# A change to a kernel

A Trainium2 kernel in raw Bass. Each change is traced through the code before it is run; then its result is given, and at the end why.

## The inputs

From the reference program:

~~~python
kernel_name = 'mk_xattn_ffn_d1_seqx_r4_9196b7'
~~~

The reference program's inputs, by name, type and shape:

~~~text
x: float32 [4, 512, 512]
ctx_1024: float32 [4, 512, 256]
L0_xattn_in_proj_w: float32 [512, 256]
L0_xattn_conv_w: float32 [512, 1, 4]
L0_xattn_conv_b: float32 [512]
L0_xattn_x_proj_w: float32 [48, 512]
L0_xattn_dt_proj_w: float32 [512, 16]
L0_xattn_dt_proj_b: float32 [512]
L0_xattn_A_log: float32 [512, 16]
L0_xattn_D: float32 [512]
L0_ffn_gate_w: float32 [16, 512]
L0_ffn_w_gate_up: float32 [16, 512, 704]
L0_ffn_w_down: float32 [16, 352, 512]
L0_ffn_shared_gate_up: float32 [512, 1408]
L0_ffn_shared_down: float32 [704, 512]
~~~

## The kernel

This version passes the check below. Parts that the changes do not touch are left out, as marked.

~~~python
import concourse.bass as bass
from concourse import mybir
from contextlib import ExitStack
F32 = mybir.dt.float32
I32 = mybir.dt.int32
U32 = mybir.dt.uint32
F32R = mybir.dt.float32r
ALU = mybir.AluOpType
ACT = mybir.ActivationFunctionType
AX = mybir.AxisListType
P = 128
B, L = 4, 512
DM, H = 256, 512
DT, NE = H // P, 16
NS, RK = 16, 16
NX = RK + 2 * NS
I = 352
IT = [(0, 128), (128, 128), (256, 96)]
KH = H // P
T = B * L
NT = T // P
TB = L // P
K = 2
UNITS = T * K // P + NE - 1
# ... lines 25 to 27 left out
GRP = 4
NG = NS // GRP
STEPS = DT * NS
RING_H, RING_G = 3, 8
# ... lines 32 to 48 left out
def sums_before(i, n):
    full = DT - 1
    slots = i * NS if not paired(i) else full * NS + (i - full) * (NS - len(PAIRED))
    return slots + n - sum(first_of_pair(i, m) for m in range(n))
def program(nc, x, ctxT, inT, convw, convb, xpT, dtT, dtb, alog, dskip, gateT, wgu, wdn, sgu, sdn, out):
    bc_d = nc.dram_tensor("bc_scratch", [B, 2 * NS, L], F32, kind="Internal").ap()
    u_d = nc.dram_tensor("u_scratch", [B, P, DT, L], F32, kind="Internal").ap()
    dt_d = nc.dram_tensor("dt_scratch", [B, P, DT, L], F32, kind="Internal").ap()
    sz_d = nc.dram_tensor("silu_z_scratch", [T, H], F32, kind="Internal").ap()
    x1_d = nc.dram_tensor("x1_scratch", [T, H], F32, kind="Internal").ap()
    xn_d = nc.dram_tensor("xn_scratch", [T + SPARE, H], F32, kind="Internal").ap()
    def batch_rows(t, b):
        return t[bass.ds(b * L, L), :].rearrange("(t p) h -> p t h", p=P)
    with ExitStack() as stack:
        def sb(name, shape, dt=F32):
            return stack.enter_context(nc.sbuf_tensor(name, shape, dt))
        def sem(name):
            return stack.enter_context(nc.semaphore(name))
        bank = [stack.enter_context(nc.psum_tensor(f"bank{i}", [P, 512], F32)) for i in range(8)]
        XIN, XDB, DTP = bank[0:2], bank[2], bank[4:8]
        HS, Y, GU, YO, TP = bank[0:3], bank[3], bank[4:6], bank[6], bank[7]
        G, U = GU
# ... lines 71 to 81 left out
        c_alog = sb("c_alog", [P, DT, NS])
        c_a = sb("c_a", [P, DT, NS])
        c_d = sb("c_d", [P, DT])
        c_gate = sb("c_gate", [P, KH, NE])
        ws_gu = sb("ws_gu", [P, KH, 4 * I])
        ws_dn = sb("ws_dn", [P, 2, 3, H])
        logits = sb("logits", [P, NT + 1, NE])
        halves = sb("halves", [P, TB])
        pre = ExitStack()
        def psb(name, shape, dt=F32):
            return pre.enter_context(nc.sbuf_tensor(name, shape, dt))
        p_ctx = psb("p_ctx", [P, 2, L])
        p_in = psb("p_in", [P, 2, H])
        p_xp = psb("p_xp", [P, DT, NX])
        p_dtw = psb("p_dtw", [RK, H])
        p_acc = psb("p_acc", [P, DT, L])
        p_u = psb("p_u", [P, DT, L])
        p_xd = psb("p_xd", [NX, L])
        p_abs = psb("p_abs", [P, 2, L])
        p_e = psb("p_e", [P, DT, L])
        p_relu = psb("p_relu", [P, DT, L])
        p_ln = psb("p_ln", [P, DT, L])
        p_ser = psb("p_ser", [P, DT, L])
        p_mask = psb("p_mask", [P, DT, L], I32)
        p_dt = psb("p_dt", [P, DT, L])
        p_x = psb("p_x", [P, TB, H])
        p_sz = psb("p_sz", [P, TB, H])
        p_st = psb("p_st", [P, TB, 6])
        p_mv = psb("p_mv", [P, TB, 2])
        p_ve = psb("p_ve", [P, TB])
        p_rs = psb("p_rs", [P, TB])
        p_nm = psb("p_nm", [P, TB])
        pre.close()
        scan = ExitStack()
# ... lines 116 to 123 stand in the diff
        e_y = sb("e_y", [P, 2, H])
# ... lines 125 to 131 stand in the diff
        f_ve = sb("f_ve", [P, TB])
        f_rs = sb("f_rs", [P, TB])
        f_nm = sb("f_nm", [P, TB])
        f_xn = sb("f_xn", [P, 2, H])
        f_xnT = sb("f_xnT", [P, TB, H])
        f_sg = sb("f_sg", [P, 2, I])
        f_h = sb("f_h", [P, 2, I])
        f_hT = sb("f_hT", [P, 2, 3, P])
        slots = ExitStack()
        def msb(name, shape, dt=F32):
            return slots.enter_context(nc.sbuf_tensor(name, shape, dt))
        m_u = msb("m_u", [P, 2, L])
        m_dt = msb("m_dt", [P, 2, L])
        m_w = msb("m_w", [P, 1, L])
        m_x = msb("m_x", [P, 2, TB, P])
        m_sz = msb("m_sz", [P, 2, L])
        m_y = msb("m_y", [P, L])
        slots.close()
        r_mx = sb("r_mx", [P, NT])
        r_e = sb("r_e", [P, NT, NE])
        r_sum = sb("r_sum", [P, NT])
        r_inv = sb("r_inv", [P, NT])
        r_s = sb("r_s", [P, NT, NE])
        r_top = sb("r_top", [P, NT, 8])
        r_ix = sb("r_ix", [P, NT, 8], U32)
        r_ixf = sb("r_ixf", [P, NT, K])
        r_m = sb("r_m", [P, K, NT, NE])
        r_ms = sb("r_ms", [P, NT, NE])
        r_tot = sb("r_tot", [P, NE, NT])
        r_res = sb("r_res", [P, NE, NT])
        r_inc = sb("r_inc", [P, NE, NT])
        r_cmp = sb("r_cmp", [P, NE, NT])
        r_nt = sb("r_nt", [P, NE])
        r_end = sb("r_end", [P, NE])
        r_base = sb("r_base", [P, NE])
        r_pos = sb("r_pos", [P, NT, NE])
        r_mp = sb("r_mp", [P, K, NT, NE])
        r_p = sb("r_p", [P, K, NT])
        r_pi = sb("r_pi", [P, K, NT], I32)
        r_qi = sb("r_qi", [P, K, NT], I32)
        r_ri = sb("r_ri", [P, K, NT], I32)
        r_q = sb("r_q", [P, K, NT])
        r_r = sb("r_r", [P, K, NT])
        r_tok = sb("r_tok", [P, K, NT])
        r_w = sb("r_w", [P, K, NT])
        t_exp = sb("t_exp", [P, UNITS + 1])
        t_expi = sb("t_expi", [P, UNITS + 1], I32)
        t_end = sb("t_end", [P, NE], I32)
        t_tok = sb("t_tok", [P, UNITS + 2], I32)
        t_w = sb("t_w", [P, UNITS + 1])
        e_sg = sb("e_sg", [P, I])
        e_h = sb("e_h", [P, 3 * P])
        beyond = sb("beyond", [P, BEYOND])
        both = ExitStack()
        bcs = both.enter_context(nc.sbuf_tensor("bcs", [P, 2, NS, L], F32))
        Bs, Cs = bcs[:, 0], bcs[:, 1]
        both.close()
        flat = dbu[:, :, :].rearrange("p n l -> p (n l)")
        r_ohr = flat[:, 0:K * NT * P].rearrange("p (c j) -> p c j", j=P)
        o = K * NT * P
        r_rhs = flat[:, o:o + K * NT * 2 * UNITS].rearrange("p (c v u) -> p c v u", v=2, u=UNITS)
        r_ohq = gs[:, :, :].rearrange("p n l -> p (n l)")[:, 0:K * NT * UNITS].rearrange("p (c u) -> p c u", u=UNITS)
# ... lines 194 to 204 stand in the diff
            z_var z_rstd z_norm sz_ready sz_stored a_exp a_ready pool_step tap_done zstat_done soft_done dummy_ready
            u0_loaded u1_loaded d0_loaded d1_loaded x0_loaded x1_loaded s0_loaded s1_loaded
            b0_loaded b1_loaded b2_loaded b3_loaded c0_loaded c1_loaded c2_loaded c3_loaded
            w_ready dbu_ready exp_done scan_done g_ready pair_ready ymm_done y_taken yT_ready x1_ready x1_stored
# ... lines 209 to 215 stand in the diff
        (const_loaded, weights_loaded, ctx_loaded, z_loaded, consts_made, tables_made,
         xin_ready, acc_ready, conv_done, u_ready, u_stored, xd_ready, xd_copied, bc_stored,
         dtp_ready, dtp_free, abs_done, e_ready, ln_ready, ser_ready, dt_ready, dt_stored,
         z_var, z_rstd, z_norm, sz_ready, sz_stored, a_exp, a_ready, pool_step, tap_done, zstat_done, soft_done,
         dummy_ready) = [s[n] for n in names[:34]]
        u_loaded = [s["u0_loaded"], s["u1_loaded"]]
        d_loaded = [s["d0_loaded"], s["d1_loaded"]]
        x_loaded = [s["x0_loaded"], s["x1_loaded"]]
        s_loaded = [s["s0_loaded"], s["s1_loaded"]]
        b_loaded = [s[f"b{q}_loaded"] for q in range(NG)]
        c_loaded = [s[f"c{q}_loaded"] for q in range(NG)]
        at = names.index("w_ready")
        (w_ready, dbu_ready, exp_done, scan_done, g_ready, pair_ready, ymm_done, y_taken, yT_ready, x1_ready, x1_stored,
         xt0_loaded, xt1_loaded, xt2_loaded, xt3_loaded, var_ready, rstd_ready, norm_ready, xn_ready, xn0_stored, xn1_stored, xnT_ready, xnT_copied, lg_ready,
         lg_copied, gate_ready, up_ready, sg_ready, h_ready, hT_ready, hT_copied, down_ready, down_added,
         out_stored, trash_stored, rt_max, rt_exp, rt_mask, rt_rank, rt_oh, rt_table,
# ... lines 232 to 239 stand in the diff
        (ex_ready, exT_copied, eg_ready, eu_ready, esg_ready, eh_ready, ehT_ready, ehT_copied,
         ey_ready, ey_taken, scattered, gated_done, tstat_done, route_step, idx_step, waits_passed) = [s[n] for n in names[at:at + 16]]
        block = stack.enter_context(nc.Block())
        def held(eng):
            eng.sem_inc(waits_passed)
        def from_one(eng, count):
            eng.sem_inc(count, 1)
        def pre_finished(eng):
            for stored in (u_stored, bc_stored, dt_stored, sz_stored):
                eng.wait_ge(stored, 1 + 16 * B)
        @block.sync
        def _(sp):
            for count in (u_stored, sz_stored, bc_stored, dt_stored, out_stored, xn0_stored, xn1_stored):
                from_one(sp, count)
            for dst, src in ((p_in[:], inT.rearrange("(t p) n -> p t n", p=P)), (c_conv[:], convw), (c_convb[:], convb),
                             (p_xp[:], xpT.rearrange("(t p) n -> p t n", p=P)), (p_dtw[:], dtT), (c_dtb[:], dtb),
                             (c_alog[:], alog), (c_d[:], dskip), (c_gate[:], gateT.rearrange("(t p) n -> p t n", p=P))):
                sp.dma_start(dst, src).then_inc(const_loaded, 16)
            def load_ctx(b):
                sp.dma_start(p_ctx[:], ctxT[bass.ds(b, 1)].rearrange("a (t p) l -> p (a t) l", p=P)).then_inc(ctx_loaded, 16)
            def load_x(b):
                sp.dma_start(p_x[:], batch_rows(x, b)).then_inc(z_loaded, 16)
            def dt_store(b):
                sp.wait_ge(dt_ready, 1 + b * DT + DT)
                sp.dma_start(dt_d[bass.ds(b, 1)].rearrange("a p t l -> p (a t) l"), p_dt[:]).then_inc(dt_stored, 16)
            def step(b, last=False):
# ... lines 266 to 269 left out
                sp.dma_start(u_d[bass.ds(b, 1)].rearrange("a p t l -> p (a t) l"), p_u[:]).then_inc(u_stored, 16)
# ... lines 271 to 275 left out
                sp.dma_start(bc_d[bass.ds(b, 1)].rearrange("a n l -> (a n) l"), p_xd[RK:NX, :]).then_inc(bc_stored, 16)
            def load_bc(b, g, which):
                dst, row, done = ((Bs, 0, b_loaded), (Cs, NS, c_loaded))[which]
                src = bc_d[bass.ds(b, 1), row + g * GRP:row + (g + 1) * GRP, :].rearrange("a n l -> a (n l)")
                sp.dma_start(dst[:, g * GRP:(g + 1) * GRP, :].rearrange("p n l -> p (n l)"),
                             src.to_broadcast([P, GRP * L])).then_inc(done[g], 16)
# ... lines 282 to 284 left out
            for c in range(2):
                for t, (r, n) in enumerate(IT):
                    sp.dma_start(ws_dn[0:n, c, t, :], sdn[c * I + r:c * I + r + n, :]).then_inc(weights_loaded, 16)
# ... lines 288 to 291 left out
            with sp.Fori(1, B - 1) as b:
# ... lines 293 to 299 left out
            def load_dtu(b, q):
                par = q % 2
                sp.dma_start(m_dt[:, par, :], dt_d[bass.ds(b, 1), :, q, :].rearrange("a p l -> p (a l)")).then_inc(d_loaded[par], 16)
                sp.dma_start(m_u[:, par, :], u_d[bass.ds(b, 1), :, q, :].rearrange("a p l -> p (a l)")).then_inc(u_loaded[par], 16)
            def load_xsz(b, q):
                par = q % 2
                sp.dma_start(m_x[:, par], batch_rows(x, b)[:, :, q * P:(q + 1) * P]).then_inc(x_loaded[par], 16)
                sp.dma_start(m_sz[:, par], sz_d[bass.ds(b * L + q * P, P), :]).then_inc(s_loaded[par], 16)
# ... lines 308 to 315 left out
            def x1_store(b, q, i):
                sp.wait_ge(x1_ready, i + 1)
                held(sp)
                sp.dma_start(batch_rows(x1_d, b)[:, :, q * P:(q + 1) * P], m_x[:, q % 2]).then_inc(x1_stored, 16)
            def xt_load(j, jb):
                sp.wait_ge(x1_stored, jb * 16 * DT + 16 * DT)
                sp.dma_start(xt[:, j[1], :], x1_d[bass.ds(j[0] * P, P), :]).then_inc(xt_loaded[j[1]], 16)
            def xn_store(j):
                sp.wait_ge(xn_ready, j[0] + 1)
                sp.dma_start(xn_d[bass.ds(j[0] * P + SPARE, P), :], f_xn[:, j[1] % 2, :]).then_inc(xn_stored[j[1] % 2], 16)
            def out_store(f):
                sp.wait_ge(down_added, 1 + f[0] + 1)
                sp.dma_start(out[bass.ds(f[0] * P, P), :], xt[:, (f[1] + 2) % 4, :]).then_inc(out_stored, 16)
            def slot(b, q, rows, last=False):
# ... lines 330 to 335 left out
                if more:
                    sp.wait_ge(y_taken, i)
                    held(sp)
# ... lines 339 to 345 left out
                if more:
                    sp.wait_ge(x1_stored, i * 16)
                    held(sp)
                    load_xsz(nb, nq)
                if rows:
                    sp.wait_ge(out_stored, 1 + j[0] * 16)
                    held(sp)
                    if q == 0:
                        xt_load(j, b - 1)
                    if q < TB - 1:
                        xt_load((j[0] + 1, q + 1), b - 1)
                if new_bc:
                    for g in range(NG):
                        sp.wait_ge(g_ready, i * NS + g * GRP + GRP)
                        load_bc(b + 1, g, 1)
                        if rows and g == 2:
                            out_store(j)
                            xn_store(j)
                elif rows:
                    out_store(j)
                    xn_store(j)
            for q in range(DT):
                slot(0, q, False)
            with sp.Fori(1, B - 1) as b:
                for q in range(DT):
                    slot(b, q, True)
            for q in range(DT):
# ... lines 373 to 381 stand in the diff
            for q in range(2):
                xt_load((first + q, q), B - 1)
            out_store((first, 0))
            sp.wait_ge(out_stored, 1 + (first + 1) * 16)
            xt_load((first + 2, 2), B - 1)
            xn_store((first, 0))
            out_store((first + 1, 1))
            sp.wait_ge(out_stored, 1 + (first + 2) * 16)
# ... lines 390 to 411 stand in the diff
        @block.tensor
        def _(pe):
            mm = nc.tensor.matmul
            for count in (xin_ready, xnT_ready, hT_ready, down_ready, eu_ready, ey_ready):
                from_one(pe, count)
            pe.wait_ge(const_loaded, 16 * 9)
            pe.wait_ge(consts_made, 6)
            def project(b):
                pe.wait_ge(ctx_loaded, b * 16 + 16)
                for q in range(DT):
                    pe.wait_ge(conv_done, b * DT + q + 1)
                    for t in range(2):
                        last = mm(XIN[q % 2][:], p_in[:, t, q * P:(q + 1) * P], p_ctx[:, t, :], start=t == 0, stop=t == 1)
                    last.then_inc(xin_ready, 1)
                pe.wait_ge(xd_copied, 1 + b)
                for q in range(DT):
                    pe.wait_ge(u_ready, b * DT + q + 1)
                    last = mm(XDB[0:NX, :], p_xp[:, q, :], p_u[:, q, :], start=q == 0, stop=q == DT - 1)
                last.then_inc(xd_ready, 1)
                pe.wait_ge(xd_copied, 1 + b + 1)
                for q in range(DT):
                    if not isinstance(b, int):
                        pe.wait_ge(dtp_free, (b - 1) * DT + q + 1)
                    mm(DTP[q][:], p_dtw[:, q * P:(q + 1) * P], p_xd[0:RK, :], start=True, stop=True).then_inc(dtp_ready, 1)
            project(0)
            with pe.Fori(1, B) as b:
# ... lines 438 to 441 left out
            def y_sum(b, q, n):
                i, k = b * DT + q, q * NS + n
# ... lines 444 to 449 left out
                else:
                    pe.wait_ge(g_ready, i * NS + n + 1)
                mm(Y[:], ident[:], gs[:, k % RING_G, :], start=n == 0, stop=n == NS - 1).then_inc(ymm_done, 1)
# ... lines 453 to 459 left out
            def xn_turn(j, x1_count):
# ... lines 461 to 463 left out
                for t in range(KH):
                    last = nc.tensor.transpose(TP[:, t * P:(t + 1) * P], f_xn[:, j[1] % 2, t * P:(t + 1) * P], ident[:])
                last.then_inc(xnT_ready, 1)
            def router(f, copied):
                pe.wait_ge(xnT_copied, 1 + copied)
                pe.wait_ge(lg_copied, 1 + f[0])
                for t in range(KH):
                    last = mm(TP[:, 0:NE], f_xnT[:, (f[1] + 3) % 4, t * P:(t + 1) * P], c_gate[:, t, :], start=t == 0, stop=t == KH - 1)
                last.then_inc(lg_ready, 1)
            def shared(f):
                at = (f[1] + 2) % 4
                lhs = [f_xnT[:, at, t * P:(t + 1) * P] for t in range(KH)]
                def rows_in(c, half):
                    dst, off, done = GU[c], half * 2 * I + c * I, (gate_ready, up_ready)[half]
                    def piece(ts):
                        if ts[0] == 0 and half == 0:
# ... lines 480 to 483 left out
                        elif ts[0] == 0:
                            pe.wait_ge(sg_ready, 2 * f[0] + c + 1)
                        for t in ts:
                            last = mm(dst[:, 0:I], lhs[t], ws_gu[:, t, off:off + I], start=t == 0, stop=t == KH - 1)
                        if ts[-1] == KH - 1:
                            last.then_inc(done, 1)
                    return [lambda: piece([0, 1]), lambda: piece([2, 3])]
                def turn(c):
                    pe.wait_ge(h_ready, 1 + 2 * f[0] + c + 1)
                    for t, (r, n) in enumerate(IT):
                        last = nc.tensor.transpose(GU[c][0:n, t * P:(t + 1) * P], f_h[:, c, r:r + n], ident[:])
                    last.then_inc(hT_ready, 1)
                def down(c, t):
# ... lines 497 to 500 left out
                    n = IT[t][1]
                    last = mm(YO[:], f_hT[0:n, c, t, :], ws_dn[0:n, c, t, :], start=c == 0 and t == 0, stop=c == 1 and t == 2)
# ... lines 503 to 506 left out
            def slot(b, q, rows):
# ... lines 508 to 518 left out
                for n in range(NS):
# ... lines 520 to 528 left out
            with pe.Fori(1, B) as b:
# ... lines 530 to 550 left out
            mm(RANK[:, 0:NT * NE], upper[:], ms, start=True, stop=True).then_inc(rt_rank, 1)
            mm(TOT[:, 0:NT * NE], ones[:], ms, start=True, stop=True).then_inc(rt_rank, 1)
            whole((NT, 0))
            for c in range(K * NT):
                if c % 8 == 0:
                    pe.wait_ge(rt_oh, c // 8 + 1)
                last = mm(TABLE[:, 0:2 * UNITS], r_ohr[:, c, :], r_rhs[:, c, :, :].rearrange("p v u -> p (v u)"),
                          start=c == 0, stop=c == K * NT - 1)
            last.then_inc(rt_table, 1)
            def x_turn(k, par, loads):
                pe.wait_ge(gx_loaded[par], loads)
                pe.wait_ge(exT_copied, k)
                for t in range(KH):
                    last = nc.tensor.transpose(TX[:, t * P:(t + 1) * P], e_x[:, par, t * P:(t + 1) * P], ident[:])
                last.then_inc(ex_ready, 1)
            def expert_of(k):
                e = pe.value_load(t_expi[0:1, bass.ds(k, 1)], min_val=0, max_val=NE - 1)
                return e, e % 2
            def in_parts(dst, lhs, rhs, first, final):
                (a_hi, a_lo), (w_hi, w_lo) = lhs, rhs
                mm(dst, a_hi, w_hi, start=first, stop=False)
                mm(dst, a_hi, w_lo, start=False, stop=False)
                return mm(dst, a_lo, w_hi, start=False, stop=final)
            def up(k, par, half, e, ring):
                if half == 0:
                    pe.wait_ge(xT_split, k + 1)
                    pe.wait_ge(gu_split, e + 1)
                dst, done, free = ((G, eg_ready, esg_ready), (U, eu_ready, eu_taken))[half]
                pe.wait_ge(free, k)
                for t in range(KH):
                    w = [a[:, bass.ds(ring, 1), t, half * I:(half + 1) * I].rearrange("p a n -> p (a n)") for a in (e_gu_hi, e_gu_lo)]
                    rows = [a[:, par, t * P:(t + 1) * P] for a in (e_xT_hi, e_xT_lo)]
                    last = in_parts(dst[:, 0:I], rows, w, t == 0, t == KH - 1)
                last.then_inc(done, 1)
            def h_turn(k):
                pe.wait_ge(eh_ready, k + 1)
                pe.wait_ge(ehT_copied, k)
                for t in range(3):
# ... lines 589 to 601 stand in the diff
                piece()
            x_turn(0, 0, 16)
            for piece in rest[SPLIT - 2:]:
                piece()
            pe.wait_ge(hT_copied, 1 + 2 * (NT + 2))
            pe.wait_ge(h_ready, 1 + 2 * (NT + 2))
            pe.wait_ge(down_added, 1 + NT + 2)
            pe.wait_ge(tables_ready, 1)
            def step(k, par, loads):
                static = isinstance(k, int)
                if not static or k > 1:
                    before = expert_of(k - 2)
                now = expert_of(k)
                if not static or k < UNITS - 1:
                    x_turn(k + 1, 1 - par, loads)
                up(k, par, 0, *now)
                if not static or k > 1:
                    down(k - 2, *before)
                if not static or k:
                    h_turn(k - 1)
                up(k, par, 1, *now)
            step(0, 0, 16)
            step(1, 1, 32)
            with pe.Fori(1, UNITS // 2) as r:
                for half in range(2):
                    step(r * 2 + half, half, (r + half) * 16 + 16)
# ... lines 628 to 632 left out
        def _(act):
# ... lines 634 to 641 left out
            def silus(b):
# ... lines 643 to 652 left out
                f(p_xd[:], XDB[0:NX, :], ACT.Copy).then_inc(xd_copied, 1)
# ... lines 654 to 668 left out
            with act.Fori(1, B) as b:
# ... lines 670 to 678 left out
            def decay(b, q, n):
                k = q * NS + n
# ... lines 681 to 685 left out
            def gate(fx, c):
                act.wait_ge(gate_ready, 2 * fx[0] + c + 1)
                act.wait_ge(h_ready, 1 + 2 * fx[0])
                f(f_sg[:, c, :], GU[c][:, 0:I], ACT.Silu).then_inc(sg_ready, 1)
            def hT_copy(fx, c):
                act.wait_ge(hT_ready, 1 + 2 * fx[0] + c + 1)
                act.wait_ge(down_ready, 1 + fx[0])
                f(f_hT[:, c, 0:2, :], GU[c][:, 0:2 * P].rearrange("p (t j) -> p t j", t=2), ACT.Copy)
                f(f_hT[0:96, c, 2, :], GU[c][0:96, 2 * P:3 * P], ACT.Copy).then_inc(hT_copied, 1)
# ... lines 695 to 699 left out
            def xnT_copy(j, past):
                act.wait_ge(xnT_ready, 1 + j[0] + 1)
                act.wait_ge(down_ready, 1 + past)
                f(f_xnT[:, j[1], :], TP[:], ACT.Copy).then_inc(xnT_copied, 1)
            def slot(b, q, rows):
                j = ((b - 1) * DT + q, q)
                for n in range(NS):
# ... lines 707 to 723 left out
            with act.Fori(1, B) as b:
# ... lines 725 to 743 left out
            xn_of(2)
            xnT_of(2)
            xn_of(3)
            whole((first + 2, 2))
            xnT_of(3)
            act.wait_ge(rt_max, 1)
            f(r_e[:], r_e[:], ACT.Exp).then_inc(rt_exp, 1)
            whole((first + 3, 3))
            whole((NT, 0))
            gate((NT + 1, 1), 0)
            gate((NT + 1, 1), 1)
            def x_copy(k, par):
                act.wait_ge(ex_ready, k + 1)
                if k:
                    act.wait_ge(xT_split, k)
                if k > 1:
                    act.wait_ge(eu_ready, 1 + k - 1)
                f(e_xT[:], TX[:], ACT.Copy)
                f(e_xT_hi[:, par, :], TX[:], ACT.Copy).then_inc(exT_copied, 1)
            def gate_of(k):
                act.wait_ge(eg_ready, k + 1)
                if k:
                    act.wait_ge(eh_ready, k)
                f(e_sg[:], G[:, 0:I], ACT.Silu).then_inc(esg_ready, 1)
            def up_of(k):
                act.wait_ge(eu_ready, 1 + k + 1)
# ... lines 770 to 781 stand in the diff
                    act.wait_ge(scattered, (k - 1) * 16)
                f(e_y[:, par, :], YO[:], ACT.Identity, scale=t_w[:, k:k + 1], bias=zero[:]).then_inc(ey_taken, 1)
            def step(k, par):
                if k < UNITS - 1:
                    x_copy(k + 1, 1 - par)
                gate_of(k)
                if k > 1:
                    weigh(k - 2, par)
                if k:
                    h_copy(k - 1)
                up_of(k)
            act.wait_ge(tables_ready, 1)
            x_copy(0, 0)
            hT_copy((NT + 1, 1), 0)
            hT_copy((NT + 1, 1), 1)
            for k in range(UNITS):
                step(k, k % 2)
            weigh(UNITS - 2, 1)
            h_copy(UNITS - 1)
            weigh(UNITS - 1, 0)
        @block.gpsimd
        def _(pool):
            g = nc.gpsimd
            g.memset(ident[:], 0.0).then_inc(pool_step, 1)
            g.memset(ones[:], 1.0).then_inc(consts_made, 1)
            g.memset(halves[:], -0.5).then_inc(consts_made, 1)
# ... lines 808 to 821 left out
            def series(b):
                for q in range(DT):
                    pool.wait_ge(e_ready, b * DT + q + 1)
                    held(pool)
# ... lines 826 to 829 left out
            with pool.Fori(1, B) as b:
# ... lines 831 to 834 left out
            def slot(b, q, rows):
# ... lines 836 to 842 left out
                for gr in range(NG):
# ... lines 844 to 846 left out
                    if not (isinstance(b, int) and i == 0):
                        pool.wait_ge(scan_done, (i - 1) * NS + gr * GRP + GRP)
                    part_ = dbu[:, gr * GRP:(gr + 1) * GRP, :]
                    w = m_w[:, 0:1, :].to_broadcast([P, GRP, L])
# ... lines 851 to 855 left out
            def pair(i, q, gr):
                n = gr * GRP + GRP - 1
                k = q * NS + n
                pool.wait_ge(g_ready, i * NS + n + 1)
                first, second = gs[:, (k - 1) % RING_G, :], gs[:, k % RING_G, :]
# ... lines 861 to 864 left out
            for q in range(DT):
                slot(0, q, False)
            with pool.Fori(1, B) as b:
                for q in range(DT):
                    slot(b, q, True)
            for gr in PAIRED:
                pair(B * DT - 1, DT - 1, gr)
            for q in range(TB):
                rstd((NT - TB + q, q))
            pool.wait_ge(tables_ready, 1)
            for par in range(2):
                pool.wait_ge(xn_stored[par], 1 + 16 * (NT // 2))
            pool.wait_ge(trash_stored, 16 * (SPARE // P))
            def gather(k):
                par = k % 2
                if k > 1:
                    pool.wait_ge(ex_ready, k - 1)
                    pool.wait_ge(gx_loaded[par], k // 2 * 16)
                pool.indirect_dma_start(e_x[:, par, :], None, xn_d, bass.IndirectOffsetOnAxis(ap=t_tok[:, k:k + 1], axis=0)).then_inc(gx_loaded[par], 16)
            def split_rows(k):
                par = k % 2
                pool.wait_ge(exT_copied, k + 1)
                g.tensor_tensor(e_xT_lo[:, par, :], e_xT[:], e_xT_hi[:, par, :].bitcast(F32), ALU.subtract).then_inc(xT_split, 1)
            def hidden_of(k):
                pool.wait_ge(esg_ready, k + 1)
                pool.wait_ge(eu_taken, k + 1)
# ... lines 891 to 899 stand in the diff
                pool.wait_ge(ey_taken, 1 + k + 1)
                pool.indirect_dma_start(out, bass.IndirectOffsetOnAxis(ap=t_tok[:, k:k + 1], axis=0), e_y[:, k % 2, :], None,
                                        compute_op=ALU.add).then_inc(scattered, 16)
            gather(0)
            gather(1)
            g.memset(e_h[:, I:3 * P], 0.0)
            split_rows(0)
            gather(2)
            pool.wait_ge(out_stored, 1 + 16 * (NT + 2))
            for k in range(UNITS):
                if k < UNITS - 1:
# ... lines 911 to 923 stand in the diff
        def _(dve):
            v = nc.vector
            for count in (dt_ready, h_ready, down_added, lg_copied, ey_taken):
                from_one(dve, count)
            dve.wait_ge(const_loaded, 16 * 9)
            dve.wait_ge(a_exp, 1)
            v.tensor_scalar(c_a[:], c_a[:], -1.0, None, ALU.mult).then_inc(a_ready, 1)
            dve.sem_inc(conv_done, 2)
            def z_stats(b):
                dve.wait_ge(z_loaded, b * 16 + 16)
                for t in range(TB):
                    last = v.bn_stats(p_st[:, t, :], p_x[:, t, :])
                last.then_inc(zstat_done, 1)
                dve.wait_ge(zstat_done, b * 2 + 1)
                dve.wait_ge(sz_ready, 1 + b * TB)
                held(dve)
                for t in range(TB):
                    last = v.bn_aggr(p_mv[:, t, :], p_st[:, t, :])
                last.then_inc(zstat_done, 1)
                dve.wait_ge(zstat_done, b * 2 + 2)
                v.tensor_scalar(p_ve[:], p_mv[:, :, 0:2][:, :, 1], EPS, None, ALU.add).then_inc(z_var, 1)
            def z_shift(b):
                dve.wait_ge(z_rstd, b + 1)
                v.scalar_tensor_tensor(p_nm[:], p_mv[:, :, 0], -1.0, p_rs[:], ALU.mult, ALU.mult).then_inc(z_norm, 1)
            def taps(b, q):
                dve.wait_ge(acc_ready, b * DT + q + 1)
                for back in range(1, 4):
                    if back > 1:
                        dve.wait_ge(tap_done, (b * DT + q) * 2 + back - 1)
                    a = p_acc[:, q, back:L]
                    ins = v.scalar_tensor_tensor(a, XIN[q % 2][:, 0:L - back], c_conv[:, q, 3 - back:4 - back], a, ALU.mult, ALU.add)
# ... lines 955 to 959 left out
            def large(b):
                dve.wait_ge(dt_stored, 1 + b * 16)
                for q in range(DT):
                    dve.wait_ge(soft_done, b * 2 * DT + DT)
                    dve.wait_ge(ln_ready, b * DT + q + 1)
                    held(dve)
# ... lines 966 to 976 left out
            with dve.Fori(1, B) as b:
# ... lines 978 to 993 left out
            def scan(b, q, n):
                k = q * NS + n
# ... lines 996 to 1000 left out
            def times_c(b, q, n):
                k = q * NS + n
# ... lines 1003 to 1005 left out
                if not (isinstance(b, int) and b == 0 and k < RING_G):
                    i, m = (b * DT + q, n - RING_G) if n >= RING_G else (b * DT + q - 1, n - RING_G + NS)
                    dve.wait_ge(ymm_done, sums_before(i, m + 1) + first_of_pair(i, m))
                v.tensor_tensor(gs[:, k % RING_G, :], HS[k % RING_H][:], Cs[:, n, :], ALU.mult).then_inc(g_ready, 1)
            def take_y(b, i, q):
                dve.wait_ge(ymm_done, sums_before(i, NS))
# ... lines 1012 to 1020 left out
            def stats(j, jb):
# ... lines 1022 to 1025 left out
                held(dve)
# ... lines 1027 to 1033 left out
            def lg_copy(f):
                dve.wait_ge(lg_ready, f[0] + 1)
                v.tensor_copy(logits[:, bass.ds(f[0], 1), :].rearrange("p a e -> p (a e)"), TP[:, 0:NE]).then_inc(lg_copied, 1)
            def hidden(f, c):
# ... lines 1038 to 1040 left out
                v.tensor_tensor(f_h[:, c, :], f_sg[:, c, :], GU[c][:, 0:I], ALU.mult).then_inc(h_ready, 1)
            def add_shared(f):
                dve.wait_ge(down_ready, 1 + f[0] + 1)
                row = xt[:, (f[1] + 2) % 4, :]
                v.tensor_tensor(row, row, YO[:], ALU.add).then_inc(down_added, 1)
            def slot(b, q, rows):
# ... lines 1047 to 1049 left out
                for n in range(NS):
# ... lines 1051 to 1072 left out
                times_c(b, q, NS - 1)
            for q in range(DT):
                slot(0, q, False)
            with dve.Fori(1, B) as b:
# ... lines 1077 to 1097 left out
            done = [0]
            def link(ins):
                done[0] += 1
                ins.then_inc(route_step, 1)
                dve.wait_ge(route_step, done[0])
            dve.wait_ge(lg_copied, 1 + NT + 1)
            lg = logits[:, 1:NT + 1, :]
            by_tile = [P, NT, NE]
            link(v.reduce_max(r_mx[:], lg, AX.X))
            v.tensor_tensor(r_e[:], lg, r_mx[:].unsqueeze(2).to_broadcast(by_tile), ALU.subtract).then_inc(rt_max, 1)
# ... lines 1108 to 1118 left out
            for c in range(K):
                v.tensor_copy(r_w[:, c, :], r_top[:, :, c])
                last = v.tensor_tensor(r_m[:, c], iota_row[:, 0:NE].unsqueeze(1).to_broadcast(by_tile),
# ... lines 1122 to 1127 left out
            link(v.tensor_copy(r_tot[:], TOT[:, 0:NT * NE].rearrange("p (t e) -> p e t", e=NE)))
# ... lines 1129 to 1132 left out
            link(v.tensor_tensor(r_cmp[:], r_inc[:, :, NT - 1:NT].to_broadcast([P, NE, NT]),
                                 r_nt[:].unsqueeze(1).to_broadcast([P, NE, NT]), ALU.is_gt))
            link(v.reduce_sum(r_nt[:], r_cmp[:], AX.X))
            link(v.tensor_scalar(r_nt[:], r_nt[:], 1.0, None, ALU.max))
            link(v.tensor_tensor_scan(r_end[:], ones[:, 0:NE], r_nt[:], 0.0, ALU.mult, ALU.add))
            v.tensor_tensor(r_te, iota_row[:, 0:UNITS].unsqueeze(2).to_broadcast([P, UNITS, NE]),
                            r_end[:].unsqueeze(1).to_broadcast([P, UNITS, NE]), ALU.is_ge)
            link(v.tensor_tensor(r_base[:], r_end[:], r_nt[:], ALU.subtract))
            link(v.tensor_scalar(r_base[:], r_base[:], float(P), None, ALU.mult))
            v.reduce_sum(t_exp[:, 0:UNITS], r_te, AX.X)
            link(v.tensor_tensor(r_inc[:], r_inc[:], r_tot[:], ALU.subtract))
            link(v.tensor_tensor(r_inc[:], r_inc[:], r_base[:].unsqueeze(2).to_broadcast([P, NE, NT]), ALU.add))
            v.tensor_copy(t_end[:], r_end[:])
            link(v.tensor_scalar(t_expi[:, 0:UNITS], t_exp[:, 0:UNITS], float(NE - 1), None, ALU.min))
            link(v.tensor_tensor(r_pos[:], RANK[:, 0:NT * NE].rearrange("p (t e) -> p t e", e=NE),
                                 r_inc[:, :, :].rearrange("p e t -> p t e"), ALU.add))
            for c in range(K):
                last = v.tensor_tensor(r_mp[:, c], r_m[:, c], r_pos[:], ALU.mult)
            link(last)
            link(v.reduce_sum(r_p[:], r_mp[:], AX.X))
            hidden((NT, 0), 0)
            link(v.tensor_copy(r_pi[:], r_p[:]))
            v.tensor_single_scalar(r_qi[:], r_pi[:], 7, ALU.logical_shift_right)
            link(v.tensor_single_scalar(r_ri[:], r_pi[:], P - 1, ALU.bitwise_and))
            v.tensor_copy(r_q[:], r_qi[:])
            link(v.tensor_copy(r_r[:], r_ri[:]))
            link(v.tensor_scalar(r_tok[:, 0, :], iota_row[:, 0:NT], float(P), float(SPARE), ALU.mult, ALU.add))
            link(v.tensor_scalar(r_tok[:, 1, :], r_tok[:, 0, :], part[:], None, ALU.add))
            link(v.tensor_copy(r_tok[:, 0, :], r_tok[:, 1, :]))
            link(v.tensor_tensor(r_tok[:], r_tok[:], r_r[:], ALU.subtract))
            hidden((NT, 0), 1)
            cs = K * NT
            col = lambda a: a[:, :, :].rearrange("p c t -> p (c t)").unsqueeze(2)
            link(v.tensor_tensor(r_ohq, iota_row[:, 0:UNITS].unsqueeze(1).to_broadcast([P, cs, UNITS]),
                                 col(r_q).to_broadcast([P, cs, UNITS]), ALU.is_equal))
            v.tensor_tensor(r_rhs[:, :, 0, :], r_ohq, col(r_tok).to_broadcast([P, cs, UNITS]), ALU.mult)
            link(v.tensor_tensor(r_rhs[:, :, 1, :], r_ohq, col(r_w).to_broadcast([P, cs, UNITS]), ALU.mult))
            for c in range(0, cs, 8):
                v.tensor_tensor(r_ohr[:, c:c + 8, :], iota_row[:].unsqueeze(1).to_broadcast([P, 8, P]),
                                col(r_r)[:, c:c + 8, :].to_broadcast([P, 8, P]), ALU.is_equal).then_inc(rt_oh, 1)
            add_shared((NT, 0))
            dve.wait_ge(rt_table, 1)
# ... lines 1175 to 1202 stand in the diff
           L0_ffn_shared_gate_up, L0_ffn_shared_down):
    import numpy as np
    import concourse.bacc as bacc
    from concourse.bass_utils import run_bass_kernel_spmd as run
    def by_channel(a):
        a = np.asarray(a)
        return a.reshape(DT, P, -1).transpose(1, 0, 2)
    data = {
        "x": np.asarray(x).reshape(T, H), "ctxT": np.asarray(ctx_1024).transpose(0, 2, 1),
        "inT": np.asarray(L0_xattn_in_proj_w).T, "convw": by_channel(L0_xattn_conv_w),
        "convb": by_channel(L0_xattn_conv_b)[:, :, 0], "xpT": np.asarray(L0_xattn_x_proj_w).T,
        "dtT": np.asarray(L0_xattn_dt_proj_w).T, "dtb": by_channel(L0_xattn_dt_proj_b)[:, :, 0],
        "alog": by_channel(L0_xattn_A_log), "dskip": by_channel(L0_xattn_D)[:, :, 0],
        "gateT": np.asarray(L0_ffn_gate_w).T, "wgu": np.asarray(L0_ffn_w_gate_up), "wdn": np.asarray(L0_ffn_w_down),
        "sgu": np.asarray(L0_ffn_shared_gate_up), "sdn": np.asarray(L0_ffn_shared_down),
    }
    nc = bacc.Bacc("TRN2", target_bir_lowering=False, num_devices=1)
    arrays, args = {}, []
    for name in _INS:
        arrays[f"in_{name}"] = np.ascontiguousarray(data[name])
        args.append(nc.dram_tensor(f"in_{name}", list(data[name].shape), F32, kind="ExternalInput").ap())
    out = nc.dram_tensor("out_rows", [T + SPARE, H], F32, kind="ExternalOutput").ap()
    program(nc, *args, out)
    r = run(nc, [arrays], core_ids=[0])
    return r.results[0]["out_rows"][SPARE:].reshape(B, L, H)
~~~

## The check

Each version is built for the chip and then run in the instruction-level simulator with its race detector on. The run must end, and the outputs must be finite and agree with the reference within bounds. A version can fail by a data race, a semaphore race, a deadlock, NaN or inf, wrong values, a read of memory that it has not written, or a refusal by the build. The simulator fills memory that was never written with NaN and refuses most reads of bytes that still belong to an earlier tile.

## Change 1, to the kernel above

~~~diff
--- before.py
+++ after.py
@@ -116,8 +116,7 @@
         dbu = scan.enter_context(nc.sbuf_tensor("dbu", [P, NS, L], F32))
         gs = scan.enter_context(nc.sbuf_tensor("gs", [P, RING_G, L], F32))
         scan.close()
-        e_dn_hi = sb("e_dn_hi", [P, 2, 3, H], F32R)
-        e_dn_lo = sb("e_dn_lo", [P, 2, 3, H], F32R)
+        e_dn = sb("e_dn", [P, 2, 3, H])
         e_xT_hi = sb("e_xT_hi", [P, 2, H], F32R)
         e_xT_lo = sb("e_xT_lo", [P, 2, H], F32R)
         e_x = sb("e_x", [P, 2, H])
@@ -125,7 +124,7 @@
         e_xT = sb("e_xT", [P, H])
         e_hT = sb("e_hT", [P, 3, P])
         e_u = sb("e_u", [P, I])
-        sb("e_end", [P, (NS + RING_G) * L - 4 * 3 * H - 9 * H - 3 * P - I])
+        sb("e_end", [P, (NS + RING_G) * L - 2 * 3 * H - 9 * H - 3 * P - I])
         xt = sb("xt", [P, TB, H])
         f_st = sb("f_st", [P, TB, 6])
         f_mv = sb("f_mv", [P, TB, 2])
@@ -194,11 +193,8 @@
         o += K * NT * 2 * UNITS
         r_te = flat[:, o:o + UNITS * NE].rearrange("p (u e) -> p u e", e=NE)
         e_gu = sb("e_gu", [P, KH, 2 * I])
-        e_dn = sb("e_dn", [P, 3, H])
         e_gu_hi = sb("e_gu_hi", [P, 2, KH, 2 * I], F32R)
         e_gu_lo = sb("e_gu_lo", [P, 2, KH, 2 * I], F32R)
-        e_hT_hi = sb("e_hT_hi", [P, 3, P], F32R)
-        e_hT_lo = sb("e_hT_lo", [P, 3, P], F32R)
         names = """const_loaded weights_loaded ctx_loaded z_loaded consts_made tables_made
             xin_ready acc_ready conv_done u_ready u_stored xd_ready xd_copied bc_stored
             dtp_ready dtp_free abs_done e_ready ln_ready ser_ready dt_ready dt_stored
@@ -209,7 +205,7 @@
             xt0_loaded xt1_loaded xt2_loaded xt3_loaded var_ready rstd_ready norm_ready xn_ready xn0_stored xn1_stored xnT_ready xnT_copied lg_ready lg_copied
             gate_ready up_ready sg_ready h_ready hT_ready hT_copied down_ready down_added out_stored
             trash_stored rt_max rt_exp rt_mask rt_rank rt_oh rt_table tables_ready
-            gu_loaded gu_split dn_loaded dn_split split_step xT_split e_taken hT_split gidx_ready w_copied
+            gu_loaded gu_split dn_loaded dn_free split_step xT_split e_taken gidx_ready w_copied
             gx0_loaded gx1_loaded ex_ready exT_copied eg_ready eu_ready esg_ready eh_ready ehT_ready ehT_copied
             ey_ready ey_taken scattered gated_done tstat_done route_step idx_step waits_passed""".split()
         s = {n: sem(n) for n in names}
@@ -232,8 +228,8 @@
          tables_ready) = [s[n] for n in names[at:at + 42]]
         xt_loaded = [xt0_loaded, xt1_loaded, xt2_loaded, xt3_loaded]
         xn_stored = [xn0_stored, xn1_stored]
-        gu_loaded, gu_split, dn_loaded, dn_split = s["gu_loaded"], s["gu_split"], s["dn_loaded"], s["dn_split"]
-        split_step, xT_split, eu_taken, hT_split = s["split_step"], s["xT_split"], s["e_taken"], s["hT_split"]
+        gu_loaded, gu_split, dn_loaded, dn_free = s["gu_loaded"], s["gu_split"], s["dn_loaded"], s["dn_free"]
+        split_step, xT_split, eu_taken = s["split_step"], s["xT_split"], s["e_taken"]
         gx_loaded = [s["gx0_loaded"], s["gx1_loaded"]]
         (gidx_ready, w_copied) = s["gidx_ready"], s["w_copied"]
         at = names.index("ex_ready")
@@ -373,9 +369,9 @@
                 slot(B - 1, q, True, last=True)
             def load_gu(e):
                 sp.dma_start(e_gu[:], wgu[bass.ds(e, 1)].rearrange("a (t p) n -> p (a t) n", p=P)).then_inc(gu_loaded, 16)
-            def load_dn(e):
-                sp.dma_start(e_dn[:, 0:2, :], wdn[bass.ds(e, 1), 0:2 * P, :].rearrange("a (t p) n -> p (a t) n", p=P)).then_inc(dn_loaded, 16)
-                sp.dma_start(e_dn[0:IT[2][1], 2, :], wdn[bass.ds(e, 1), 2 * P:I, :].rearrange("a p n -> (a p) n")).then_inc(dn_loaded, 16)
+            def load_dn(e, ring):
+                sp.dma_start(e_dn[:, ring, 0:2, :], wdn[bass.ds(e, 1), 0:2 * P, :].rearrange("a (t p) n -> p (a t) n", p=P)).then_inc(dn_loaded, 16)
+                sp.dma_start(e_dn[0:IT[2][1], ring, 2, :], wdn[bass.ds(e, 1), 2 * P:I, :].rearrange("a p n -> (a p) n")).then_inc(dn_loaded, 16)
             x1_store(B - 1, DT - 1, B * DT - 1)
             first = NT - TB
             sp.wait_ge(out_stored, 1 + first * 16)
@@ -390,22 +386,25 @@
             xt_load((NT - 1, TB - 1), B - 1)
             sp.wait_ge(g_ready, B * STEPS)
             load_gu(0)
-            load_dn(0)
+            load_dn(0, 0)
             for q in range(1, TB):
                 xn_store((first + q, q))
             for f in range(first + 2, NT + 1):
                 out_store((f, f % TB))
-            def next_expert(e):
+            def next_gu(e):
                 sp.wait_ge(gu_split, e)
                 held(sp)
                 load_gu(e)
-                sp.wait_ge(dn_split, e)
-                held(sp)
-                load_dn(e)
-            next_expert(1)
+            next_gu(1)
+            load_dn(1, 1)
             out_store((NT + 1, 1))
-            with sp.Fori(2, NE) as e:
-                next_expert(e)
+            with sp.Fori(1, NE // 2) as r:
+                for ring in range(2):
+                    e = r * 2 + ring
+                    next_gu(e)
+                    sp.wait_ge(dn_free, e - 1)
+                    held(sp)
+                    load_dn(e, ring)
             sp.wait_ge(scattered, 16 * UNITS)
             sp.wait_ge(out_stored, 1 + 16 * (NT + 2))
             sp.wait_ge(trash_stored, 16 * (SPARE // P))
@@ -589,13 +588,13 @@
                     last = nc.tensor.transpose(TH[:, t * P:(t + 1) * P], e_h[:, t * P:(t + 1) * P], ident[:])
                 last.then_inc(ehT_ready, 1)
             def down(k, e, ring):
-                pe.wait_ge(hT_split, k + 1)
-                pe.wait_ge(dn_split, e + 1)
+                pe.wait_ge(ehT_copied, k + 1)
+                pe.wait_ge(dn_loaded, e * 32 + 32)
                 pe.wait_ge(ey_taken, 1 + k)
                 for t in range(3):
                     n = IT[t][1]
-                    w = [a[0:n, bass.ds(ring, 1), t, :].rearrange("p a n -> p (a n)") for a in (e_dn_hi, e_dn_lo)]
-                    last = in_parts(YO[:], [a[0:n, t, :] for a in (e_hT_hi, e_hT_lo)], w, t == 0, t == 2)
+                    w = e_dn[0:n, bass.ds(ring, 1), t, :].rearrange("p a n -> p (a n)")
+                    last = mm(YO[:], e_hT[0:n, t, :], w, start=t == 0, stop=t == 2)
                 last.then_inc(ey_ready, 1)
             rest = shared((NT + 1, 1))
             for piece in rest[:SPLIT - 2]:
@@ -770,12 +769,9 @@
                 f(e_u[:], U[:, 0:I], ACT.Copy).then_inc(eu_taken, 1)
             def h_copy(k):
                 act.wait_ge(ehT_ready, k + 1)
-                if k:
-                    act.wait_ge(hT_split, k)
                 act.wait_ge(ey_ready, 1 + k)
                 src = TH[:, 0:3 * P].rearrange("p (t j) -> p t j", j=P)
-                f(e_hT[:], src, ACT.Copy)
-                f(e_hT_hi[:], src, ACT.Copy).then_inc(ehT_copied, 1)
+                f(e_hT[:], src, ACT.Copy).then_inc(ehT_copied, 1)
             def weigh(k, par):
                 act.wait_ge(ey_ready, 1 + k + 1)
                 if k > 1:
@@ -891,9 +887,6 @@
                 if k:
                     pool.wait_ge(ehT_ready, k)
                 g.tensor_tensor(e_h[:, 0:I], e_sg[:], e_u[:], ALU.mult).then_inc(eh_ready, 1)
-            def split_hidden(k):
-                pool.wait_ge(ehT_copied, k + 1)
-                g.tensor_tensor(e_hT_lo[:], e_hT[:], e_hT_hi[:].bitcast(F32), ALU.subtract).then_inc(hT_split, 1)
             def scatter(k):
                 if k:
                     pool.wait_ge(scattered, k * 16)
@@ -911,13 +904,10 @@
                     split_rows(k + 1)
                 if k + 3 < UNITS:
                     gather(k + 3)
-                if k:
-                    split_hidden(k - 1)
                 hidden_of(k)
                 if k > 1:
                     scatter(k - 2)
             scatter(UNITS - 2)
-            split_hidden(UNITS - 1)
             scatter(UNITS - 1)
             pool.wait_ge(scattered, 16 * UNITS)
         @block.vector
@@ -1175,28 +1165,24 @@
             v.tensor_copy(t_w[:, 0:UNITS], TABLE[:, UNITS:2 * UNITS])
             link(v.tensor_scalar(t_tok[:, 0:UNITS], TABLE[:, 0:UNITS], part[:], None, ALU.add))
             v.tensor_copy(t_w[:, UNITS:UNITS + 1], part[:]).then_inc(tables_ready, 1)
-            def split(e, ring, end):
-                for raw, hi, lo, loaded, used, done, pieces in (
-                        (e_gu, e_gu_hi, e_gu_lo, (gu_loaded, 16), eu_ready, gu_split, ((P, slice(0, KH)),)),
-                        (e_dn, e_dn_hi, e_dn_lo, (dn_loaded, 32), ey_ready, dn_split, ((P, slice(0, 2)), (IT[2][1], slice(2, 3))))):
-                    dve.wait_ge(loaded[0], (e + 1) * loaded[1])
-                    if end is not None:
-                        dve.wait_ge(used, 1 + end)
-                    for n, ts in pieces:
-                        last = v.tensor_copy(hi[0:n, ring, ts, :], raw[0:n, ts, :])
-                    last.then_inc(split_step, 1)
-                    dve.wait_ge(split_step, 2 * e + (1 if raw is e_gu else 2))
-                    for n, ts in pieces:
-                        last = v.tensor_tensor(lo[0:n, ring, ts, :], raw[0:n, ts, :], hi[0:n, ring, ts, :].bitcast(F32), ALU.subtract)
-                    last.then_inc(done, 1)
-            split(0, 0, None)
+            def split(e, ring, end, used):
+                dve.wait_ge(gu_loaded, (e + 1) * 16)
+                if end is not None:
+                    dve.wait_ge(eu_ready, 1 + end)
+                v.tensor_copy(e_gu_hi[:, ring], e_gu[:]).then_inc(split_step, 1)
+                dve.wait_ge(split_step, e + 1)
+                v.tensor_tensor(e_gu_lo[:, ring], e_gu[:], e_gu_hi[:, ring].bitcast(F32), ALU.subtract).then_inc(gu_split, 1)
+                if used is not None:
+                    dve.wait_ge(ey_ready, 1 + used)
+                    dve.sem_inc(dn_free, 1)
+            split(0, 0, None, None)
             whole((NT + 1, 1))
-            split(1, 1, None)
+            split(1, 1, None, None)
             with dve.Fori(1, NE // 2) as r:
                 for ring in range(2):
                     e = r * 2 + ring
                     end = dve.value_load(t_end[0:1, bass.ds(e - 2, 1)], min_val=0, max_val=UNITS)
-                    split(e, ring, end)
+                    split(e, ring, end, end)
 _INS = ["x", "ctxT", "inT", "convw", "convb", "xpT", "dtT", "dtb", "alog", "dskip", "gateT", "wgu", "wdn", "sgu", "sdn"]
 def kernel(x, ctx_1024, L0_xattn_in_proj_w, L0_xattn_conv_w, L0_xattn_conv_b, L0_xattn_x_proj_w, L0_xattn_dt_proj_w,
            L0_xattn_dt_proj_b, L0_xattn_A_log, L0_xattn_D, L0_ffn_gate_w, L0_ffn_w_gate_up, L0_ffn_w_down,
~~~

### Trace

1. The diff, hunk by hunk.
- SBUF overlay: `e_dn_hi`/`e_dn_lo` (F32R) become one fp32 `e_dn` [P, 2, 3, H], and `e_end` is resized.
- Tail allocations: the old `e_dn` [P, 3, H], `e_hT_hi` and `e_hT_lo` go.
- Names: `dn_split` becomes `dn_free`, and `hT_split` goes.
- SP: `load_dn(e, ring)` writes `e_dn[:, ring]`. `next_gu` is separated, and dn loads for e >= 2 wait for `dn_free`.
- PE: `down` waits for `ehT_copied` and `dn_loaded` and does three fp32 matmuls.
- ACT: `h_copy` writes only `e_hT`.
- Pool: `split_hidden` goes.
- DVE: `split` handles gate/up only, then waits for `ey_ready` and increments `dn_free`.

2. Overlay arithmetic. The region freed by `scan.close()` holds `dbu` (16*512 = 8192 floats) and then `gs` (8*512 = 4096), 12288 in all. With H = 512, the old hi/lo pair took 4*3*512 = 6144 floats. The new `e_dn` takes 2*3*512 = 3072, and `e_end` grows by 3072. The total is unchanged, so `xt` and everything after it up to `e_gu` keep their addresses. At the tail, 1536 + 384 + 384 floats vanish, so space shrinks.

3. Name slices. `names[:34]` and the 42 names from `w_ready` end before the altered line. `names.index("ex_ready")` is looked up afresh. `e_taken` stays. These unpackings remain aligned.

4. `down` operands. `e_hT[0:n, t, :]` and `e_dn[0:n, ring, t, :]` are both fp32, the output is `YO` with 512 columns in one bank, and n = 128, 128, 96 matches `IT`. Rows 96..127 of piece 2 are never loaded, and never read either. The operands are legal.

5. `e_hT` is a single buffer. Can `h_copy(k)` overwrite it under `down(k-1)`? `act.wait_ge(ey_ready, 1 + k)` needs `down(k-1)`, because the count starts at 1. In the other direction, `pe.wait_ge(ehT_copied, k + 1)` covers the read. TH is protected by `h_turn`'s `pe.wait_ge(ehT_copied, k)`. The removed `hT_split` waits guarded the hi/lo split, which is gone.

6. Can the new DVE wait deadlock? Take e = 2 and call `t_end[0]` E. `split(2,...)` waits for `eu_ready` 1+E and increments `gu_split` to 3 before waiting for `ey_ready` 1+E. PE runs `down(E-1)` in step E+1, after `up(E+1, 0)`, whose expert is at most 2 and so needs `gu_split` >= 3. That is already given. SP's `dn_free >= e - 1` is 1 for e = 2, met by this first increment. For e = 15 it is 14, met by the fourteenth (e = 2..15). The cycle is absent.

7. Ring reuse. Expert e replaces expert e-2 in `e_dn[:, e % 2]`. `dn_free` = e-1 follows `ey_ready` >= 1 + `t_end[e-2]`, by which time every unit of expert e-2 has finished `down`. That reuse is ordered.

8. Who else uses the new bytes of `e_dn`? It starts where `dbu` starts, so ring 0 is floats 0..1535 and ring 1 is floats 1536..3071 of each partition. The router also uses `dbu`: `r_ohr = flat[:, 0:K * NT * P]`, with K*NT*P = 2*16*128 = 4096 floats, covers both rings. `r_rhs` starts at 4096.

9. When is ring 0 loaded? SP does `sp.wait_ge(g_ready, B * STEPS)`, `load_gu(0)`, `load_dn(0, 0)`. That wait covers the scan's last product, so the scan's reads of `dbu` are past. It says nothing about routing. The DVE then works through softmax, ranking and positions, and only later writes `v.tensor_tensor(r_ohr[:, c:c + 8, :], ... ALU.is_equal).then_inc(rt_oh, 1)`. Chunk c = 0 is 8*128 = 1024 floats, all in ring 0, and chunk c = 8 covers the other 512 of ring 0.

10. Does any line order those DVE writes against the DMA? The only remaining waiter on `dn_loaded` is PE's `pe.wait_ge(dn_loaded, e * 32 + 32)` inside `down`, which first runs at step 2, after `tables_ready`. The printed DVE waits in the router name `route_step`, `lg_copied`, `rt_table` and similar, none of them dn loads. The unprinted lines 1108-1118, 1122-1127 and 1129-1132 come before the one-hots. The diff's context shows no use of `dn_loaded` there. SP's `g_ready` condition is met at the scan's end, and the load waits for nothing in the router. So no wait on `dn_loaded` orders the DMA write into `e_dn[:, 0]` against the DVE write of `r_ohr`, nor against PE's read of `r_ohr[:, c, :]` for TABLE.

11. Was this present before? The old DMA target was the separate tail `e_dn`, and the region's start was first written by `split(0, 0, None)` on the DVE, after `dve.wait_ge(rt_table, 1)`. The change moved the write from after the tables to before them.

12. Consequence by value. In the likely timing the DMA lands first, the one-hots overwrite it, and nothing reloads expert 0's weights. `down` for expert 0 would then multiply by zeros and ones. That makes wrong values too, if the run got that far.

13. Ring 1: `load_dn(1, 1)` follows `next_gu(1)`, hence `gu_split` >= 1, hence `split(0)` after `rt_table`. The one-hot reads are finished, so ring 1 is free of this conflict.

14. Counting on `dn_loaded`. `load_dn(1, 1)` waits only for `gu_split`, and no wait of SP's names `dn_loaded`. Were the two loads in flight together, PE's wait for 32 could be met by a mix of increments from loads 0 and 1. The Trainium skill's DMA page says two DMAs in flight sharing one semaphore can satisfy a wait before the earlier one has landed, and that completion is not FIFO per issuing engine. The old `dn_split` wait serialised the loads. That would be a semaphore race as well, but its DMA is issued only after `split(0)`, later than the `r_ohr` writes.

15. Weighing. Two suspects stand: the overlap of `load_dn(0, 0)` with `r_ohr` in `dbu`, and the shared `dn_loaded` count. The overlap comes first, at the first one-hot write. A semaphore race would come later, and wrong values later still. The forecast is a data race on the start of the `dbu` region.

Verdict before the run: it fails with a data race (chance of passing: 3 in 100).

### Result

The version read memory that it had not written, or went out of bounds.

~~~text
RuntimeError: Attempt to read data for sbuf tensor e_dn (id: 46) accessed memory that's potentially conflicting with
  - dbu (line 116, 
~~~

## Trying a fix

Step 9 found it: `load_dn(0, 0)` lands before the one-hots reuse `dbu`, so `down` reads `e_dn` bytes that are `dbu`'s again, as step 12 traced. Tensor id 46 is `e_dn`; line 116 is `dbu`; the rest is cut. Step 14's shared `dn_loaded` count gets waits of its own too.

~~~diff
--- before.py
+++ after.py
@@ -387,5 +387,4 @@
             sp.wait_ge(g_ready, B * STEPS)
             load_gu(0)
-            load_dn(0, 0)
             for q in range(1, TB):
                 xn_store((first + q, q))
@@ -397,4 +396,7 @@
                 load_gu(e)
             next_gu(1)
+            load_dn(0, 0)
+            sp.wait_ge(dn_loaded, 32)
+            held(sp)
             load_dn(1, 1)
             out_store((NT + 1, 1))
@@ -404,4 +406,6 @@
                     next_gu(e)
                     sp.wait_ge(dn_free, e - 1)
+                    held(sp)
+                    sp.wait_ge(dn_loaded, e * 32)
                     held(sp)
                     load_dn(e, ring)
~~~

`next_gu(1)` waits for `gu_split` 1, which follows `rt_table`, so the one-hots are written and read before `load_dn(0, 0)` starts. Each later load waits for `e * 32`, so its increments follow those that PE counts. SP waits only on its own earlier DMAs there, which adds no cycle. The remaining risk is a fault in the fp32 `down` path or ring reuse that the refused read hid; steps 5 to 7 hold. Chance of passing: 87 in 100.

The patched version passed the check.

The patched version passed; it was not run on a chip. The pass confirms the moved `load_dn(0, 0)`. The patch cures the overlap and orders later loads on `dn_loaded`. Expert 0's down load no longer overlaps the routing, and each down load waits for the one before it to land. The fp32 `e_dn` and the dropped splits stay.

## Why change 1 failed

The rule comes from the check: it refuses most reads of bytes that still belong to an earlier tile. Before the change, the DMA went to a separate `e_dn`, and `split(0, 0, None)` filled the overlay after `dve.wait_ge(rt_table, 1)`.

A chip would be harmed (not run): expert 0 would multiply by zeros and ones.

The trace in hindsight. Steps 8 to 10 found the overlap; the class was lost in step 15. Step 12 described the bytes rightly and said "if the run got that far"; step 15 did not ask whether the read of `e_dn` would be refused. The check refused this read of bytes owned by another tensor, so the sequence ends at PE's read of `e_dn`, before any value is compared. Step 15 assumed, without checking, that the pair of writes is unordered and reported at "the first one-hot write". The DMA lands first here, and the refused read follows. The detector had reported no race between the two writes when the run stopped.

Step 14 named loads 0 and 1 only. The loop's loads, too, have no wait of SP's on `dn_loaded`: they wait for `dn_free` at `e - 1`. The first run stopped at the refused read and reported no semaphore race before it.

To carry over. When a change moves a DMA target into an overlaid region, list every later write through the other names before the first read. If one falls between the load and its read, expect this checker to refuse the read, if no race between the two writes ends the run first.
